# A change to a kernel

A Trainium2 kernel in raw Bass. Each change is traced through the code before it is run; then its result is given, and at the end why.

## The inputs

The reference program's inputs, by name, type and shape:

~~~text
x: float32 [16, 128, 256]
ctx_2048: float32 [16, 128, 256]
g_xattn: float32 [1]
g_ffn: float32 [1]
L0_xattn_Wq: float32 [512, 256]
L0_xattn_Wk: float32 [256, 64]
L0_xattn_Wv: float32 [256, 64]
L0_xattn_Wsk: float32 [256, 64]
L0_xattn_Wsv: float32 [256, 64]
L0_xattn_Wo: float32 [256, 256]
L0_ffn_Wq: float32 [256, 512]
L0_ffn_keys: float32 [4, 128, 2, 64]
L0_ffn_e_down: float32 [2048, 256]
L0_ffn_e_up: float32 [2048, 256]
~~~

## The kernel

This version passes the check below. Parts that the changes do not touch are left out, as marked.

~~~python
from contextlib import ExitStack
import numpy as np
import concourse.bass as bass
from concourse import mybir
F32 = mybir.dt.float32
BF16 = mybir.dt.bfloat16
U32 = mybir.dt.uint32
ALU = mybir.AluOpType
ACT = mybir.ActivationFunctionType
AX_X = mybir.AxisListType.X
B, T, HID = 16, 128, 256
KC = HID // 128
NH, NKV, D = 32, 8, 8
NP = NH // 2
W_SSM, W_ATT = 64, 32
QB = 64
K1, K2, K3 = 128, 128, 96
KALL = K1 + K2 + K3
A3_LO = T - K3
Q_PART = [0, 0, 0, 1, 1, 2]
K_RUNS = [(0, 3), (3, 2), (5, 1)]
R_QK = len(Q_PART) * D
R_ALIBI, N_ALIBI = R_QK, 3
R_MASK = R_ALIBI + N_ALIBI
R_MAX, N_MAX = R_MASK + QB, 2
ROWS = R_MAX + N_MAX
MASKED = -1e30
FH, FK, DK, NK, E = 4, 8, 64, 128, 2048
NI1 = E // NK
NPICK = FH * FK
NG = T // 4
EPS = 1e-5
STORES = 5 * 16
QK_DMAS = (len(Q_PART) + len(K_RUNS)) * 16
M_DMAS = N_MAX * 16
N_STREAM = 7
O_COLS = [0, (NP + N_STREAM - 1) * (D + 1)]
UP_MAX, UP_SPLIT = 4, 8
NFILL = 12
def past(i, n):
    return not isinstance(i, int) or i >= n
def program(nc, x, ctx_t, g, wq, wk, wv, wsk, wsv, wo, fwq, keys_t, down_t, up,
            c_ident, c_krows, c_qrows, c_iota2, c_iota1, c_ranks, out):
    st = ExitStack()
    with st:
        def sb(name, shape, dt=F32):
            return st.enter_context(nc.sbuf_tensor(name, shape, dt))
        def ps(name):
            return st.enter_context(nc.psum_tensor(name, [128, 512], F32))
        def sem(name):
            return st.enter_context(nc.semaphore(name))
        wq_sb = sb("wq_sb", [128, 2 * KC, HID])
        wk_sb = sb("wk_sb", [128, 2, KC, NKV * D])
        wv_sb = sb("wv_sb", [128, 2, KC, NKV * D])
        wo_sb = sb("wo_sb", [128, 2, HID])
        fwq_sb = sb("fwq_sb", [128, KC, 2 * FH * DK])
        keys_sb = sb("keys_sb", [128, FH, NK])
        down_sb = sb("down_sb", [128, KC, E])
        up_sb = sb("up_sb", [128, NI1, HID])
        ident = sb("ident", [128, 128])
        iota2 = sb("iota2", [128, NK, NG], BF16)
        iota1 = sb("iota1", [128, 4, NI1, NG], BF16)
        ranks = sb("ranks", [128, FK])
        gates = sb("gates", [128, 2])
        half_neg = sb("half_neg", [128, 1])
        x_in = sb("x_in", [128, HID])
        x_res = sb("x_res", [128, HID])
        ctx_sb = sb("ctx_sb", [128, KC, T])
        stats = sb("stats", [128, 6])
        mv = sb("mv", [128, 2])
# ... lines 71 to 74 left out
        qk_parts = sb("qk_parts", [128, 3, 3 * T], BF16)
        qk_rest = sb("qk_rest", [128, 3 * T])
        q_op = sb("q_op", [ROWS, NP, 2, 2 * QB], BF16)
        k_op = sb("k_op", [ROWS, NKV, KALL], BF16)
        v_sb = sb("v_sb", [128, 3, NKV + N_STREAM - 1, D + 1])
        m_neg = sb("m_neg", [128, NP, 2])
        mt_parts = sb("mt_parts", [2 * NP, N_MAX, 128], BF16)
        probs = sb("probs", [128, 2, 3, 512])
# ... lines 83 to 92 left out
        xn2_t = sb("xn2_t", [128, KC, T])
# ... lines 94 to 110 left out
        w_rest = sb("w_rest", [128, NG])
        hot2 = sb("hot2", [128, NK, NG], BF16)
        hot1 = sb("hot1", [128, 4 * NI1, NG], BF16)
        w_hot1 = sb("w_hot1", [128, 3, 4 * NI1, NG], BF16)
        hs = sb("hs", [128, NI1, T])
        act_t = sb("act_t", [128, NI1, T])
        y = sb("y", [128, HID])
        q_scratch = nc.dram_tensor("q_scratch", (3, D, NP, 2 * T), BF16, kind="Internal").ap()
        k_scratch = nc.dram_tensor("k_scratch", (3, D, NKV, KALL), BF16, kind="Internal").ap()
        score_ps = [ps("score_ps0"), ps("score_ps1")]
        o_ps = ps("o_ps")
        att_ps = ps("att_ps")
        h_ps = [ps("h_ps0"), ps("h_ps1")]
        c_ps = ps("c_ps")
        ffn_ps = ps("ffn_ps")
        coef_ps = [c_ps, h_ps[0], h_ps[1], c_ps]
        att_w_loaded = sem("att_w_loaded")
        ffn_w_loaded = sem("ffn_w_loaded")
        up_loaded = sem("up_loaded")
        x_loaded = sem("x_loaded")
        ctx_loaded = sem("ctx_loaded")
        res_loaded = sem("res_loaded")
# ... lines 133 to 144 left out
        qk_projected = sem("qk_projected")
        v_projected = sem("v_projected")
        v_ready = sem("v_ready")
        first_v_ready = sem("first_v_ready")
        hi_ready = sem("hi_ready")
        rest_ready = sem("rest_ready")
        mid_ready = sem("mid_ready")
        parts_ready = sem("parts_ready")
        max_filled = sem("max_filled")
# ... lines 154 to 157 left out
        exp_done = sem("exp_done")
        pv_done = sem("pv_done")
        o_normed = sem("o_normed")
# ... lines 161 to 172 left out
        sims_ready = sem("sims_ready")
        hot2_ready = sem("hot2_ready")
        hot1_ready = sem("hot1_ready")
        h_filled = sem("h_filled")
        hs_ready = sem("hs_ready")
        coef_filled = sem("coef_filled")
        act_ready = sem("act_ready")
# ... lines 180 to 184 left out
        def _(sp):
            def load(dst, src, s):
                sp.dma_start(dst, src).then_inc(s, 16)
# ... lines 188 to 211 left out
            def prefetch(i):
                sp.wait_ge(xn_ready, i)
                load(x_in[:, :], x[i, :, :], x_loaded)
                sp.wait_ge(v_projected, i)
                load(ctx_sb[:, :, :], ctx_t[i, :, :, :], ctx_loaded)
            def residual(i):
                sp.wait_ge(x2_ready, i)
                load(x_res[:, :], x[i, :, :], res_loaded)
            def maxima(i):
                sp.wait_ge(max_split, i + 1)
                for part in range(N_MAX):
                    row = R_MAX + part
                    load(q_op[row:row + 1, :, :, :].rearrange("r p b t -> r (p b) t"), mt_parts[:, part, :], max_loaded)
            def store(j):
                sp.wait_ge(y_ready, j + 1)
                sp.dma_start(out[j, :, :], y[:, :]).then_inc(out_stored, 16)
# ... lines 228 to 258 left out
        def _(pool):
            pool.memset(half_neg[:, :], -0.5).then_inc(setup_done, 1)
            pool.memset(v_sb[:, :, :, :], 1.0).then_inc(setup_done, 1)
            pool.wait_ge(setup_done, 1)
            def norm1(i):
                pool.wait_ge(var_ready, i + 1)
                pool.tensor_tensor(rstd[:, :], var_eps[:, :], half_neg[:, :], ALU.pow).then_inc(rstd_ready, 1)
            def norm2(i):
                pool.wait_ge(var2_ready, i + 1)
                pool.tensor_tensor(rstd2[:, :], var_eps2[:, :], half_neg[:, :], ALU.pow).then_inc(rstd2_ready, 1)
            norm1(0)
            with pool.Fori(1, B) as i:
                norm1(i)
                norm2(i - 1)
            norm2(B - 1)
        @block.scalar
        def _(act):
            act.wait_ge(att_w_loaded, 10 * 16)
            nc.scalar.mul(wq_sb[:, :, :], wq_sb[:, :, :], float(D) ** -0.5).then_inc(wq_scaled, 1)
            nc.scalar.activation(gates[:, :], gates[:, :], ACT.Tanh).then_inc(gates_ready, 1)
            act.wait_ge(setup_done, 2)
            def att_head(i):
                act.wait_ge(xn_transposed, i + 1)
                nc.scalar.copy(xn_t[:, :, :], att_ps[:, 0:KC * T].rearrange("p (k t) -> p k t", t=T)).then_inc(xn_t_ready, 1)
            def att_parts(i):
                act.wait_ge(qk_projected, i + 1)
                act.wait_ge(parts_stored, STORES * i)
                blocks = "p (h b q) -> p b h q"
                nc.scalar.copy(qk_parts[:, 0, 0:2 * T].rearrange("p (b h q) -> p b h q", b=2, h=2),
                               score_ps[0][:, 0:2 * T].rearrange(blocks, h=2, b=2))
                nc.scalar.copy(qk_parts[:, 0, 2 * T:3 * T], score_ps[0][:, 2 * T:3 * T]).then_inc(hi_ready, 1)
                act.wait_ge(v_projected, i + 1)
                v = score_ps[1][:, 0:3 * NKV * D].rearrange("p (n h d) -> p n h d", n=3, d=D)
                nc.scalar.copy(v_sb[:, 1, 0:NKV, 0:D], v[:, 1])
                nc.scalar.copy(v_sb[0:K3, 2, 0:NKV, 0:D], v[0:K3, 2]).then_inc(v_ready, 1)
                act.wait_ge(rest_ready, i + 1)
                nc.scalar.copy(qk_parts[:, 1, :], qk_rest[:, :]).then_inc(mid_ready, 1)
            def ffn_head(j):
                act.wait_ge(xn2_transposed, j + 1)
                nc.scalar.copy(xn2_t[:, :, :], ffn_ps[:, 0:KC * T].rearrange("p (k t) -> p k t", t=T)).then_inc(xn2_t_ready, 1)
            def ffn_sims(j):
                act.wait_ge(fq_projected, j + 1)
                nc.scalar.copy(fq_t[:, :, :], c_ps[:, :].rearrange("p (h t) -> p h t", t=T)).then_inc(fq_t_ready, 1)
                act.wait_ge(sims_filled, j + 1)
                for half in range(2):
                    nc.scalar.copy(sims[:, half], h_ps[half][:, :].rearrange("p (h n) -> p h n", n=NK)).then_inc(sims_ready, 1)
            def silus(j):
                for c in range(4):
                    act.wait_ge(h_filled, 4 * j + c + 1)
                    nc.scalar.activation(hs[:, 4 * c:4 * c + 4, :].rearrange("p a t -> p (a t)"), h_ps[c % 2][:, :],
                                         ACT.Silu).then_inc(hs_ready, 1)
            def exps(i):
                for c in range(4):
                    if c or past(i, 1):
                        act.wait_ge(pv_done, 4 * i + c - 1)
                    for s in range(3):
                        n = 3 * c + s
                        keys = K3 if s == 2 else 128
                        act.wait_ge(scores_filled, NFILL * i + n + 1)
                        nc.scalar.activation(probs[0:keys, c % 2, s, :], score_ps[n % 2][0:keys, :], ACT.Exp).then_inc(exp_done, 1)
            def att_tail(i):
                act.wait_ge(o_transposed, i + 1)
                src = att_ps[:, 0:2 * 128].rearrange("p (b h q) -> p h b q", b=2, h=2)
                nc.scalar.copy(o_t[:, :, :].rearrange("p h (b q) -> p h b q", b=2), src).then_inc(o_t_ready, 1)
            def batch(i, att, mid):
                if mid:
                    exps(i - 1)
                if att:
                    att_head(i)
                    att_parts(i)
                if mid:
                    att_tail(i - 1)
                    ffn_head(i - 1)
                    ffn_sims(i - 1)
                    silus(i - 1)
            batch(0, True, False)
            batch(1, True, True)
            with act.Fori(2, B) as i:
                batch(i, True, True)
            batch(B, False, True)
        @block.vector
        def _(dve):
            v = nc.vector
            steps = {"n": 0}
            def link(ins):
                steps["n"] += 1
                ins.then_inc(dve_step, 1)
                dve.wait_ge(dve_step, steps["n"])
            def restart():
                dve.sem_clear(dve_step)
                steps["n"] = 0
            def norm_stats(src, stats, mv, var_eps, var_sem):
                link(v.bn_stats(stats[:, :], src[:, :]))
                link(v.bn_aggr(mv[:, :], stats[:, :]))
                v.tensor_scalar_add(var_eps[:, :], mv[:, 1:2], EPS).then_inc(var_sem, 1)
            def norm_apply(src, mv, rstd, xn, sem):
                v.tensor_scalar(xn[:, :], src[:, :], mv[:, 0:1], rstd[:, 0:1], ALU.subtract, ALU.mult).then_inc(sem, 1)
            def att_parts(i):
                dve.wait_ge(hi_ready, i + 1)
                blocks, put = "p (h b q) -> p b h q", "p (b h q) -> p b h q"
                v.tensor_tensor(qk_rest[:, 0:2 * T].rearrange(put, b=2, h=2), score_ps[0][:, 0:2 * T].rearrange(blocks, h=2, b=2),
                                qk_parts[:, 0, 0:2 * T].rearrange(put, b=2, h=2), ALU.subtract)
                v.tensor_tensor(qk_rest[:, 2 * T:3 * T], score_ps[0][:, 2 * T:3 * T], qk_parts[:, 0, 2 * T:3 * T],
                                ALU.subtract).then_inc(rest_ready, 1)
                dve.wait_ge(mid_ready, i + 1)
                v.tensor_tensor(qk_parts[:, 2, :], qk_rest[:, :], qk_parts[:, 1, :], ALU.subtract).then_inc(parts_ready, 1)
            def first_v(upper):
                r = slice(64 * upper, 64 * upper + 64)
                src = score_ps[1][r, (1 - upper) * NKV * D:(2 - upper) * NKV * D]
                v.tensor_copy(v_sb[r, 0, 0:NKV, 0:D], src.rearrange("p (h d) -> p h d", d=D)).then_inc(first_v_ready, 1)
            def top(j, att):
                for half in range(2):
                    dve.wait_ge(sims_ready, 2 * j + half + 1)
                    if att:
                        first_v(half)
                    for h in range(FH):
                        last = v.max(top_s[:, half, h], sims[:, half, h])
                link(last)
                for half in range(2):
                    for h in range(FH):
                        last = v.max_index(top_i[:, half, h], top_s[:, half, h], sims[:, half, h])
                link(v.tensor_tensor(pair_s[:, :, :, :], top_s[:, 0].unsqueeze(3).broadcast_to([128, FH, FK, FK]),
                                     top_s[:, 1].unsqueeze(2).broadcast_to([128, FH, FK, FK]), ALU.add))
                v.tensor_copy(top_if[:, :, :], top_i[:, :, :, :].rearrange("p a h k -> p (a h) k"))
                for h in range(FH):
                    last = v.max(fin_s[:, h], pair_s[:, h].rearrange("p a b -> p (a b)"))
                link(last)
                for h in range(FH):
                    last = v.max_index(fin_i[:, h * FK:(h + 1) * FK], fin_s[:, h], pair_s[:, h].rearrange("p a b -> p (a b)"))
                link(last)
                v.tensor_scalar(rank12[:, 0, :], fin_i[:, :], 3, None, ALU.logical_shift_right)
                link(v.tensor_scalar(rank12[:, 1, :], fin_i[:, :], FK - 1, None, ALU.bitwise_and))
                link(v.tensor_tensor(hot_r[:, :, :],
                                     rank12[:, :, :].rearrange("p a n -> p (a n)").unsqueeze(2).broadcast_to([128, 2 * NPICK, FK]),
                                     ranks[:, :].unsqueeze(1).broadcast_to([128, 2 * NPICK, FK]), ALU.is_equal))
                link(v.tensor_tensor(val_r[:, :, :].rearrange("p (a k) r -> p a k r", k=FK),
                                     hot_r[:, :, :].rearrange("p (a k) r -> p a k r", k=FK),
                                     top_if[:, :, :].unsqueeze(2).broadcast_to([128, 2 * FH, FK, FK]), ALU.mult))
                link(v.tensor_reduce(pick_i[:, :, :].rearrange("p a n -> p (a n)"), val_r[:, :, :], AX_X, ALU.add))
                v.tensor_scalar(beyond[:, :], pick_i[:, 0, :], float(NI1), float(NK - 1), ALU.is_ge, ALU.mult)
                v.tensor_scalar(picks[:, 0, :], pick_i[:, 0, :], float(NI1 - 1), None, ALU.min)
                link(v.tensor_scalar(picks[:, 2, :], fin_s[:, :, :].rearrange("p h k -> p (h k)"), 0.0, None, ALU.max))
                link(v.tensor_tensor(picks[:, 1, :], pick_i[:, 1, :], beyond[:, :], ALU.max))
                link(v.transpose(picks_t[:, :, :].rearrange("p a g -> p (a g)"), picks[:, :, :].rearrange("p a n -> p (a n)")))
                v.tensor_copy(ib[:, :, :], picks_t[:, 0:2, :])
                link(v.tensor_copy(w_parts[:, 0, :], picks_t[:, 2, :]))
                link(v.tensor_tensor(w_rest[:, :], picks_t[:, 2, :], w_parts[:, 0, :], ALU.subtract))
                link(v.tensor_copy(w_parts[:, 1, :], w_rest[:, :]))
                link(v.tensor_tensor(w_parts[:, 2, :], w_rest[:, :], w_parts[:, 1, :], ALU.subtract))
            def one_hots(j):
                v.tensor_tensor(hot2[:, :, :], iota2[:, :, :], ib[:, 1, :].unsqueeze(1).broadcast_to([128, NK, NG]),
                                ALU.is_equal).then_inc(hot2_ready, 1)
                link(v.tensor_tensor(hot1[:, :, :], iota1[:, :, :, :].rearrange("p j a g -> p (j a) g"),
                                     ib[:, 0, :].unsqueeze(1).broadcast_to([128, 4 * NI1, NG]), ALU.is_equal))
                for part in range(3):
                    v.tensor_tensor(w_hot1[:, part], hot1[:, :, :],
                                    w_parts[:, part, :].unsqueeze(1).broadcast_to([128, 4 * NI1, NG]), ALU.mult).then_inc(hot1_ready, 1)
            def maxima(i, n):
                dve.wait_ge(max_filled, NFILL * i + n + 1)
                bank = score_ps[n % 2]
                if n < 4:
                    dst, src = m_neg[:, 4 * n:4 * n + 4, 0], bank[:, :].rearrange("p (a k) -> p a k", k=K1)
                else:
                    m = n - 4
                    dst = m_neg[:, 2 * m:2 * m + 2, 1]
                    src = bank[:, 0:2 * (K2 + K3)].rearrange("p (a k) -> p a k", k=K2 + K3)
                v.tensor_reduce(dst, src, AX_X, ALU.max, negate=True).then_inc(max_taken, 1)
            def max_parts(i):
                dve.wait_ge(max_transposed, i + 1)
                dve.wait_ge(max_loaded, M_DMAS * i)
                mt = att_ps[0:2 * NP, 2 * T:3 * T]
                link(v.tensor_copy(mt_parts[:, 0, :], mt))
                v.tensor_tensor(mt_parts[:, 1, :], mt, mt_parts[:, 0, :], ALU.subtract).then_inc(max_split, 1)
            def activations(k, c):
                dve.wait_ge(coef_filled, 4 * k + c + 1)
                if c == 0:
                    dve.wait_ge(hs_ready, 4 * k + 4)
                gs = slice(c * 8, c * 8 + 8)
                view = "p a (j g) -> p g j a"
                v.tensor_tensor(act_t[:, :, :].rearrange(view, j=4)[:, gs],
                                coef_ps[c][:, :].rearrange("p (g j a) -> p g j a", j=4, a=NI1),
                                hs[:, :, :].rearrange(view, j=4)[:, gs], ALU.mult).then_inc(act_ready, 1)
            def ffn_tail(k):
                dve.wait_ge(up_done, k + 1)
                v.scalar_tensor_tensor(out=y[:, :], in0=ffn_ps[:, HID:2 * HID], scalar=gates[:, 1:2], in1=x2_last[:, :],
                                       op0=ALU.mult, op1=ALU.add).then_inc(y_ready, 1)
            def att_normalise(i):
                dve.wait_ge(pv_done, 4 * i + 4)
                o = [o_ps[:, at:at + NP * (D + 1)].rearrange("p (n d) -> p n d", d=D + 1) for at in O_COLS]
                v.reciprocal(rden[:, 0], o[0][:, :, D])
                link(v.reciprocal(rden[:, 1], o[1][:, :, D]))
                for qb in range(2):
                    v.tensor_tensor(o_norm[:, qb], o[qb][:, :, 0:D], rden[:, qb].unsqueeze(2).broadcast_to([128, NP, D]),
                                    ALU.mult).then_inc(o_normed, 1)
            def att_residual(i):
                dve.wait_ge(wo_done, i + 1)
                dve.wait_ge(res_loaded, 16 * i + 16)
                v.scalar_tensor_tensor(out=x2[:, :], in0=att_ps[:, HID:2 * HID], scalar=gates[:, 0:1], in1=x_res[:, :],
                                       op0=ALU.mult, op1=ALU.add).then_inc(x2_ready, 1)
            def batch(i, att, mid, late, last):
                j, k = i - 1, i - 2
                if att:
                    dve.wait_ge(x_loaded, 16 * i + 16)
                    norm_stats(x_in, stats, mv, var_eps, var_ready)
                    dve.wait_ge(rstd_ready, i + 1)
                    if mid:
                        dve.wait_ge(xn_transposed, i)
                    norm_apply(x_in, mv, rstd, xn, xn_ready)
                if late:
                    one_hots(k)
                if last:
                    if not att:
                        dve.wait_ge(out_stored, 16 * (i - 3))
                    ffn_tail(i - 3)
                    dve.wait_ge(y_ready, i - 2)
                if late:
                    link(v.tensor_copy(x2_last[:, :], x2[:, :]))
                if mid:
                    att_normalise(j)
                if att:
                    att_parts(i)
                if mid:
                    att_residual(j)
                    dve.wait_ge(x2_ready, j + 1)
                    norm_stats(x2, stats2, mv2, var_eps2, var2_ready)
                if late:
                    activations(k, 0)
                if mid:
                    dve.wait_ge(rstd2_ready, j + 1)
                    if late:
                        dve.wait_ge(xn2_transposed, j)
                    norm_apply(x2, mv2, rstd2, xn2, xn2_ready)
                if late:
                    for c in range(1, 4):
                        activations(k, c)
                if att:
                    dve.wait_ge(v_projected, i + 1)
                    if not mid:
                        first_v(0)
                        first_v(1)
                if mid:
                    top(j, att)
                if att:
                    for n in range(NFILL):
                        maxima(i, n)
                    max_parts(i)
            dve.wait_ge(gates_ready, 1)
            batch(0, True, False, False, False)
            restart()
            dve.wait_ge(ffn_w_loaded, 6 * 16)
            batch(1, True, True, False, False)
            restart()
            batch(2, True, True, True, False)
            with dve.Fori(3, B) as i:
                restart()
                batch(i, True, True, True, True)
            restart()
            batch(B, False, True, True, True)
            batch(B + 1, False, False, True, True)
            batch(B + 2, False, False, False, True)
        @block.tensor
        def _(pe):
            mm = nc.tensor.matmul
            def att_head(i):
                pe.wait_ge(xn_ready, i + 1)
                if past(i, 2):
                    pe.wait_ge(o_t_ready, i - 1)
                for k in range(KC):
                    last = nc.tensor.transpose(att_ps[:, k * T:(k + 1) * T], xn[:, k * 128:(k + 1) * 128], ident[:, :])
                last.then_inc(xn_transposed, 1)
            def ffn_head(j):
                pe.wait_ge(xn2_ready, j + 1)
                for k in range(KC):
                    last = nc.tensor.transpose(ffn_ps[:, k * T:(k + 1) * T], xn2[:, k * 128:(k + 1) * 128], ident[:, :])
                last.then_inc(xn2_transposed, 1)
            def project(i):
                pe.wait_ge(ctx_loaded, 16 * i + 16)
                pe.wait_ge(xn_t_ready, i + 1)
                if past(i, 1):
                    pe.wait_ge(exp_done, NFILL * i)
                src = [ctx_sb, xn_t]
                for c in range(2):
                    for k in range(2 * KC):
                        mm(score_ps[0][:, c * T:(c + 1) * T], wq_sb[:, k, c * 128:(c + 1) * 128],
                           src[k // KC][:, k % KC, :], start=(k == 0), stop=(k == 2 * KC - 1))
                for a in range(2):
                    for k in range(KC):
                        last = mm(score_ps[0][64 * a:64 * a + 64, 2 * T:3 * T], wk_sb[:, a, k, :], src[a][:, k, :],
                                  start=(k == 0), stop=(k == KC - 1))
                last.then_inc(qk_projected, 1)
                n = NKV * D
                for slot, a, rows, lo, m in ((0, 1, 64, 0, 64), (1, 0, 0, 0, T), (2, 1, 0, A3_LO, K3)):
                    for k in range(KC):
                        last = mm(score_ps[1][rows:rows + m, slot * n:(slot + 1) * n], src[a][:, k, lo:lo + m],
                                  wv_sb[:, a, k, :], start=(k == 0), stop=(k == KC - 1))
                last.then_inc(v_projected, 1)
            def sub_keys(j, late):
                pe.wait_ge(xn2_t_ready, j + 1)
                if late:
                    pe.wait_ge(act_ready, 4 * j)
                for h in range(FH):
                    for k in range(KC):
                        last = mm(c_ps[:, h * T:(h + 1) * T], fwq_sb[:, k, h * 128:(h + 1) * 128], xn2_t[:, k, :],
                                  start=(k == 0), stop=(k == KC - 1))
                last.then_inc(fq_projected, 1)
                pe.wait_ge(fq_t_ready, j + 1)
                for h in range(FH):
                    for half in range(2):
                        r = slice(64 * half, 64 * half + 64)
                        last = mm(h_ps[half][:, h * NK:(h + 1) * NK], fq_t[r, h, :], keys_sb[r, h, :], start=True, stop=True)
                last.then_inc(sims_filled, 1)
            def hidden(j, c):
                if c < 2:
                    pe.wait_ge(sims_ready, 2 * j + c + 1)
                else:
                    pe.wait_ge(hs_ready, 4 * j + c - 1)
                for a in range(4):
                    for k in range(KC):
                        at = (4 * c + a) * NK
                        last = mm(h_ps[c % 2][:, a * T:(a + 1) * T], down_sb[:, k, at:at + NK], xn2_t[:, k, :],
                                  start=(k == 0), stop=(k == KC - 1))
                last.then_inc(h_filled, 1)
            def max_scores(i, n):
                if n == 0:
                    pe.wait_ge(operands_loaded, QK_DMAS * (i + 1))
                    pe.wait_ge(rest_ready, i + 1)
                elif n == 1:
                    pe.wait_ge(v_ready, i + 1)
                    pe.wait_ge(first_v_ready, 2 * i + 2)
                else:
                    pe.wait_ge(max_taken, NFILL * i + n - 1)
                qb = 0 if n < 4 else 1
                pairs = range(4 * n, 4 * n + 4) if n < 4 else range(2 * (n - 4), 2 * (n - 4) + 2)
                lo, width = (0, K1) if qb == 0 else (K1, K2 + K3)
                for at, p in enumerate(pairs):
                    last = mm(score_ps[n % 2][:, at * width:(at + 1) * width],
                              q_op[0:R_MAX, p, qb, :],
                              k_op[0:R_MAX, p // 2, lo:lo + width], start=True, stop=True)
                last.then_inc(max_filled, 1)
            def transpose_max(i):
                pe.wait_ge(max_taken, NFILL * i + NFILL)
                if past(i, 1):
                    pe.wait_ge(x2_ready, i)
                nc.tensor.transpose(att_ps[0:2 * NP, 2 * T:3 * T], m_neg[:, :, :].rearrange("p n b -> p (n b)"),
                                    ident[:, :]).then_inc(max_transposed, 1)
            def coefficients(j, c):
                if c == 0:
                    pe.wait_ge(hot2_ready, j + 1)
                    pe.wait_ge(hot1_ready, 3 * j + 3)
                elif c < 3:
                    pe.wait_ge(hs_ready, 4 * j + 2 + c)
                else:
                    pe.wait_ge(act_ready, 4 * j + 1)
                for gi in range(8):
                    gg = 8 * c + gi
                    for part in range(3):
                        last = mm(coef_ps[c][:, gi * 64:(gi + 1) * 64], hot2[:, :, gg], w_hot1[:, part, :, gg],
                                  start=(part == 0), stop=(part == 2))
                last.then_inc(coef_filled, 1)
            def scores(i, c, s):
                n = 3 * c + s
                if n == 0:
                    pe.wait_ge(max_loaded, M_DMAS * (i + 1))
                if n >= 2:
                    pe.wait_ge(exp_done, NFILL * i + n - 1)
                bank = score_ps[n % 2]
                for at in range(2):
                    kv = 2 * c + (at if s == 2 else s)
                    tile = 2 if s == 2 else at
                    qb = 0 if tile == 0 else 1
                    lo, keys = ((0, K1), (K1, K2), (K1 + K2, K3))[tile]
                    last = mm(bank[0:keys, at * 256:(at + 1) * 256], k_op[:, kv, lo:lo + keys],
                              q_op[:, 2 * kv:2 * kv + 2, qb, :], start=True, stop=True)
                last.then_inc(scores_filled, 1)
            def times_v(i, c):
                pe.wait_ge(exp_done, NFILL * i + 3 * c + 3)
                if c == 0 and past(i, 1):
                    pe.wait_ge(o_normed, 2 * i)
                for h in range(2):
                    kv = 2 * c + h
                    for pair in range(2):
                        p = 2 * kv + pair
                        cols = slice(pair * 128, pair * 128 + 128)
                        cols2 = slice(256 + pair * 128, 256 + pair * 128 + 128)
                        cols3 = slice(h * 256 + pair * 128, h * 256 + pair * 128 + 128)
                        w, n = D + 1, N_STREAM * (D + 1)
                        o0, o1 = (o_ps[:, at + p * w:at + p * w + n] for at in O_COLS)
                        v = v_sb[:, :, kv:kv + N_STREAM, :].rearrange("p t h d -> p t (h d)")
                        mm(o0, probs[:, c % 2, h, cols], v[:, 0], start=True, stop=True)
                        mm(o1, probs[:, c % 2, h, cols2], v[:, 1], start=True, stop=False)
                        last = mm(o1, probs[0:K3, c % 2, 2, cols3], v[0:K3, 2], start=False, stop=True)
                last.then_inc(pv_done, 1)
            def up_project(j, a):
                last = mm(ffn_ps[:, HID:2 * HID], act_t[:, a, :], up_sb[:, a, :], start=(a == 0), stop=(a == NI1 - 1))
                if a == NI1 - 1:
                    last.then_inc(up_done, 1)
            def att_tail(i):
                pe.wait_ge(o_normed, 2 * i + 2)
                for qb in range(2):
                    last = nc.tensor.transpose(att_ps[:, qb * 128:(qb + 1) * 128],
                                               o_norm[:, qb].rearrange("p n d -> p (n d)"), ident[:, :])
                last.then_inc(o_transposed, 1)
                pe.wait_ge(o_t_ready, i + 1)
                for h in range(2):
                    last = mm(att_ps[:, HID:2 * HID], o_t[:, h, :], wo_sb[:, h, :], start=(h == 0), stop=(h == 1))
                last.then_inc(wo_done, 1)
            def batch(i, att, mid, late, last):
                j, k = i - 1, i - 2
                rest = list(range(UP_SPLIT, NI1)) if last else []
                for c in range(5):
                    if mid and c < 4:
                        for s in range(3):
                            scores(j, c, s)
                    for a in rest[2 * c:2 * c + 2]:
                        up_project(i - 3, a)
                    if mid and c:
                        times_v(j, c - 1)
                if att:
                    att_head(i)
                    project(i)
                if mid:
                    att_tail(j)
                if late:
                    for c in range(4):
                        coefficients(k, c)
                if mid:
                    ffn_head(j)
                    sub_keys(j, late)
                    for c in range(3):
                        hidden(j, c)
                if late:
                    pe.wait_ge(act_ready, 4 * k + 4)
                for n in range(NFILL):
                    if att:
                        max_scores(i, n)
                    if late and n % 2 and n // 2 < UP_MAX:
                        up_project(k, n // 2)
                if att:
                    transpose_max(i)
                if mid:
                    hidden(j, 3)
                if late:
                    for a in range(UP_MAX, UP_SPLIT):
                        up_project(k, a)
            pe.wait_ge(att_w_loaded, 10 * 16)
            pe.wait_ge(wq_scaled, 1)
            pe.wait_ge(setup_done, 2)
            batch(0, True, False, False, False)
            pe.wait_ge(ffn_w_loaded, 6 * 16)
            batch(1, True, True, False, False)
            pe.wait_ge(up_loaded, 16)
            batch(2, True, True, True, False)
            with pe.Fori(3, B) as i:
                batch(i, True, True, True, True)
            batch(B, False, True, True, True)
            batch(B + 1, False, False, True, True)
            batch(B + 2, False, False, False, True)
def constants():
    bf = np.dtype("bfloat16")
    keys = np.concatenate([np.arange(QB), np.arange(QB), np.arange(T), np.arange(A3_LO, T)])
    window = np.concatenate([np.full(QB, W_SSM), np.full(QB, W_ATT), np.full(K2, W_SSM), np.full(K3, W_ATT)])
    first = np.concatenate([np.zeros(K1), np.full(K2 + K3, QB)])
    delta = first[None, :] + np.arange(QB)[:, None] - keys[None, :]
    krows = np.concatenate([
# ... lines 723 to 727 left out
    slope = np.power(np.float32(2.0), (-8.0 * np.arange(NH, dtype=np.float32) / NH).astype(np.float32)).astype(np.float32)
    rest, parts = slope, []
    for _ in range(N_ALIBI):
        parts.append(rest.astype(bf))
        rest = rest - parts[-1].astype(np.float32)
# ... lines 733 to 745 left out
def kernel(x, ctx_2048, g_xattn, g_ffn, L0_xattn_Wq, L0_xattn_Wk, L0_xattn_Wv, L0_xattn_Wsk, L0_xattn_Wsv,
# ... lines 747 to 767 left out
    for name, v in arrays.items():
        arrays[name] = v = np.ascontiguousarray(v)
        aps.append(nc.dram_tensor(name, v.shape, mybir.dt.from_np(v.dtype), kind="ExternalInput").ap())
    aps.append(nc.dram_tensor("out", (B, T, HID), F32, kind="ExternalOutput").ap())
# ... lines 772 to 775 left out
~~~

## The check

Each version is built for the chip and then run in the instruction-level simulator with its race detector on. The run must end, and the outputs must be finite and agree with the reference within bounds. A version can fail by a data race, a semaphore race, a deadlock, NaN or inf, wrong values, a read of memory that it has not written, or a refusal by the build. The simulator fills memory that was never written with NaN and refuses most reads of bytes that still belong to an earlier tile. The race detector takes semaphore waits and drains, with what follows from them, as order. Queue order serves between TensorE's matmuls and transposes, except in the row-tile case below; on another engine it does not order a compute instruction's write after an earlier compute instruction's read, whatever the distance. It also counts as data races, when nothing orders them, two engines on one PSUM bank and 32-partition quadrant, reads included; two matmuls from different row tiles of one tiling mode into one bank and quadrant; and two Pool instructions in which different Q7 cores both read or both write the same 16 partitions, the cores being counted from each operand's start partition. A wait on an engine's compute instruction covers its earlier compute instructions. Most reads of SBUF or PSUM bytes last written under another tensor's name are refused, padding included.

## Change 1, to the kernel above

~~~diff
--- before.py
+++ after.py
@@ -35,7 +35,7 @@
 M_DMAS = N_MAX * 16
 N_STREAM = 7
 O_COLS = [0, (NP + N_STREAM - 1) * (D + 1)]
-UP_MAX, UP_SPLIT = 4, 8
+UP_QUERY, UP_SIMS, UP_MAX, UP_SPLIT = 2, 3, 7, 12
 NFILL = 12
 def past(i, n):
     return not isinstance(i, int) or i >= n
@@ -123,7 +123,7 @@
         h_ps = [ps("h_ps0"), ps("h_ps1")]
         c_ps = ps("c_ps")
         ffn_ps = ps("ffn_ps")
-        coef_ps = [c_ps, h_ps[0], h_ps[1], c_ps]
+        coef_ps = [h_ps[0], h_ps[1], c_ps, h_ps[0]]
         att_w_loaded = sem("att_w_loaded")
         ffn_w_loaded = sem("ffn_w_loaded")
         up_loaded = sem("up_loaded")
@@ -280,19 +280,21 @@
             def att_head(i):
                 act.wait_ge(xn_transposed, i + 1)
                 nc.scalar.copy(xn_t[:, :, :], att_ps[:, 0:KC * T].rearrange("p (k t) -> p k t", t=T)).then_inc(xn_t_ready, 1)
-            def att_parts(i):
+            def att_parts(i, mid):
                 act.wait_ge(qk_projected, i + 1)
                 act.wait_ge(parts_stored, STORES * i)
                 blocks = "p (h b q) -> p b h q"
                 nc.scalar.copy(qk_parts[:, 0, 0:2 * T].rearrange("p (b h q) -> p b h q", b=2, h=2),
                                score_ps[0][:, 0:2 * T].rearrange(blocks, h=2, b=2))
                 nc.scalar.copy(qk_parts[:, 0, 2 * T:3 * T], score_ps[0][:, 2 * T:3 * T]).then_inc(hi_ready, 1)
+                if mid:
+                    att_tail(i - 1)
+                act.wait_ge(rest_ready, i + 1)
+                nc.scalar.copy(qk_parts[:, 1, :], qk_rest[:, :]).then_inc(mid_ready, 1)
                 act.wait_ge(v_projected, i + 1)
                 v = score_ps[1][:, 0:3 * NKV * D].rearrange("p (n h d) -> p n h d", n=3, d=D)
                 nc.scalar.copy(v_sb[:, 1, 0:NKV, 0:D], v[:, 1])
                 nc.scalar.copy(v_sb[0:K3, 2, 0:NKV, 0:D], v[0:K3, 2]).then_inc(v_ready, 1)
-                act.wait_ge(rest_ready, i + 1)
-                nc.scalar.copy(qk_parts[:, 1, :], qk_rest[:, :]).then_inc(mid_ready, 1)
             def ffn_head(j):
                 act.wait_ge(xn2_transposed, j + 1)
                 nc.scalar.copy(xn2_t[:, :, :], ffn_ps[:, 0:KC * T].rearrange("p (k t) -> p k t", t=T)).then_inc(xn2_t_ready, 1)
@@ -325,9 +327,10 @@
                     exps(i - 1)
                 if att:
                     att_head(i)
-                    att_parts(i)
-                if mid:
-                    att_tail(i - 1)
+                    att_parts(i, mid)
+                if mid:
+                    if not att:
+                        att_tail(i - 1)
                     ffn_head(i - 1)
                     ffn_sims(i - 1)
                     silus(i - 1)
@@ -366,11 +369,8 @@
                 r = slice(64 * upper, 64 * upper + 64)
                 src = score_ps[1][r, (1 - upper) * NKV * D:(2 - upper) * NKV * D]
                 v.tensor_copy(v_sb[r, 0, 0:NKV, 0:D], src.rearrange("p (h d) -> p h d", d=D)).then_inc(first_v_ready, 1)
-            def top(j, att):
+            def top(j):
                 for half in range(2):
-                    dve.wait_ge(sims_ready, 2 * j + half + 1)
-                    if att:
-                        first_v(half)
                     for h in range(FH):
                         last = v.max(top_s[:, half, h], sims[:, half, h])
                 link(last)
@@ -463,8 +463,13 @@
                     dve.wait_ge(rstd_ready, i + 1)
                     if mid:
                         dve.wait_ge(xn_transposed, i)
+                    if late:
+                        dve.wait_ge(sims_ready, 2 * k + 2)
                     norm_apply(x_in, mv, rstd, xn, xn_ready)
                 if late:
+                    if not att:
+                        dve.wait_ge(sims_ready, 2 * k + 2)
+                    top(k)
                     one_hots(k)
                 if last:
                     if not att:
@@ -493,12 +498,8 @@
                         activations(k, c)
                 if att:
                     dve.wait_ge(v_projected, i + 1)
-                    if not mid:
-                        first_v(0)
-                        first_v(1)
-                if mid:
-                    top(j, att)
-                if att:
+                    first_v(0)
+                    first_v(1)
                     for n in range(NFILL):
                         maxima(i, n)
                     max_parts(i)
@@ -519,7 +520,7 @@
         @block.tensor
         def _(pe):
             mm = nc.tensor.matmul
-            def att_head(i):
+            def transpose_xn(i):
                 pe.wait_ge(xn_ready, i + 1)
                 if past(i, 2):
                     pe.wait_ge(o_t_ready, i - 1)
@@ -552,32 +553,36 @@
                         last = mm(score_ps[1][rows:rows + m, slot * n:(slot + 1) * n], src[a][:, k, lo:lo + m],
                                   wv_sb[:, a, k, :], start=(k == 0), stop=(k == KC - 1))
                 last.then_inc(v_projected, 1)
-            def sub_keys(j, late):
+            def query(j, late):
                 pe.wait_ge(xn2_t_ready, j + 1)
                 if late:
-                    pe.wait_ge(act_ready, 4 * j)
+                    pe.wait_ge(act_ready, 4 * j - 1)
                 for h in range(FH):
                     for k in range(KC):
                         last = mm(c_ps[:, h * T:(h + 1) * T], fwq_sb[:, k, h * 128:(h + 1) * 128], xn2_t[:, k, :],
                                   start=(k == 0), stop=(k == KC - 1))
                 last.then_inc(fq_projected, 1)
+            def sub_keys(j, late):
                 pe.wait_ge(fq_t_ready, j + 1)
+                if late:
+                    pe.wait_ge(act_ready, 4 * j)
                 for h in range(FH):
                     for half in range(2):
                         r = slice(64 * half, 64 * half + 64)
                         last = mm(h_ps[half][:, h * NK:(h + 1) * NK], fq_t[r, h, :], keys_sb[r, h, :], start=True, stop=True)
                 last.then_inc(sims_filled, 1)
-            def hidden(j, c):
-                if c < 2:
-                    pe.wait_ge(sims_ready, 2 * j + c + 1)
-                else:
-                    pe.wait_ge(hs_ready, 4 * j + c - 1)
-                for a in range(4):
-                    for k in range(KC):
-                        at = (4 * c + a) * NK
-                        last = mm(h_ps[c % 2][:, a * T:(a + 1) * T], down_sb[:, k, at:at + NK], xn2_t[:, k, :],
-                                  start=(k == 0), stop=(k == KC - 1))
-                last.then_inc(h_filled, 1)
+            def hidden(j, a):
+                c = a // 4
+                if a == 4 * c:
+                    if c < 2:
+                        pe.wait_ge(sims_ready, 2 * j + c + 1)
+                    else:
+                        pe.wait_ge(hs_ready, 4 * j + c - 1)
+                for k in range(KC):
+                    last = mm(h_ps[c % 2][:, a % 4 * T:(a % 4 + 1) * T], down_sb[:, k, a * NK:(a + 1) * NK],
+                              xn2_t[:, k, :], start=(k == 0), stop=(k == KC - 1))
+                if a == 4 * c + 3:
+                    last.then_inc(h_filled, 1)
             def max_scores(i, n):
                 if n == 0:
                     pe.wait_ge(operands_loaded, QK_DMAS * (i + 1))
@@ -605,9 +610,8 @@
                 if c == 0:
                     pe.wait_ge(hot2_ready, j + 1)
                     pe.wait_ge(hot1_ready, 3 * j + 3)
-                elif c < 3:
-                    pe.wait_ge(hs_ready, 4 * j + 2 + c)
-                else:
+                    pe.wait_ge(hs_ready, 4 * j + 4)
+                elif c == 3:
                     pe.wait_ge(act_ready, 4 * j + 1)
                 for gi in range(8):
                     gg = 8 * c + gi
@@ -615,8 +619,8 @@
                         last = mm(coef_ps[c][:, gi * 64:(gi + 1) * 64], hot2[:, :, gg], w_hot1[:, part, :, gg],
                                   start=(part == 0), stop=(part == 2))
                 last.then_inc(coef_filled, 1)
-            def scores(i, c, s):
-                n = 3 * c + s
+            def scores(i, n):
+                c, s = n // 3, n % 3
                 if n == 0:
                     pe.wait_ge(max_loaded, M_DMAS * (i + 1))
                 if n >= 2:
@@ -630,73 +634,92 @@
                     last = mm(bank[0:keys, at * 256:(at + 1) * 256], k_op[:, kv, lo:lo + keys],
                               q_op[:, 2 * kv:2 * kv + 2, qb, :], start=True, stop=True)
                 last.then_inc(scores_filled, 1)
-            def times_v(i, c):
-                pe.wait_ge(exp_done, NFILL * i + 3 * c + 3)
-                if c == 0 and past(i, 1):
-                    pe.wait_ge(o_normed, 2 * i)
-                for h in range(2):
-                    kv = 2 * c + h
-                    for pair in range(2):
-                        p = 2 * kv + pair
-                        cols = slice(pair * 128, pair * 128 + 128)
-                        cols2 = slice(256 + pair * 128, 256 + pair * 128 + 128)
-                        cols3 = slice(h * 256 + pair * 128, h * 256 + pair * 128 + 128)
-                        w, n = D + 1, N_STREAM * (D + 1)
-                        o0, o1 = (o_ps[:, at + p * w:at + p * w + n] for at in O_COLS)
-                        v = v_sb[:, :, kv:kv + N_STREAM, :].rearrange("p t h d -> p t (h d)")
-                        mm(o0, probs[:, c % 2, h, cols], v[:, 0], start=True, stop=True)
-                        mm(o1, probs[:, c % 2, h, cols2], v[:, 1], start=True, stop=False)
-                        last = mm(o1, probs[0:K3, c % 2, 2, cols3], v[0:K3, 2], start=False, stop=True)
-                last.then_inc(pv_done, 1)
+            def times_v(i, c, h):
+                if h == 0:
+                    pe.wait_ge(exp_done, NFILL * i + 3 * c + 3)
+                    if c == 0 and past(i, 1):
+                        pe.wait_ge(o_normed, 2 * i)
+                kv = 2 * c + h
+                for pair in range(2):
+                    p = 2 * kv + pair
+                    cols = slice(pair * 128, pair * 128 + 128)
+                    cols2 = slice(256 + pair * 128, 256 + pair * 128 + 128)
+                    cols3 = slice(h * 256 + pair * 128, h * 256 + pair * 128 + 128)
+                    w, n = D + 1, N_STREAM * (D + 1)
+                    o0, o1 = (o_ps[:, at + p * w:at + p * w + n] for at in O_COLS)
+                    v = v_sb[:, :, kv:kv + N_STREAM, :].rearrange("p t h d -> p t (h d)")
+                    mm(o0, probs[:, c % 2, h, cols], v[:, 0], start=True, stop=True)
+                    mm(o1, probs[:, c % 2, h, cols2], v[:, 1], start=True, stop=False)
+                    last = mm(o1, probs[0:K3, c % 2, 2, cols3], v[0:K3, 2], start=False, stop=True)
+                if h == 1:
+                    last.then_inc(pv_done, 1)
             def up_project(j, a):
                 last = mm(ffn_ps[:, HID:2 * HID], act_t[:, a, :], up_sb[:, a, :], start=(a == 0), stop=(a == NI1 - 1))
                 if a == NI1 - 1:
                     last.then_inc(up_done, 1)
-            def att_tail(i):
+            def transpose_o(i):
                 pe.wait_ge(o_normed, 2 * i + 2)
                 for qb in range(2):
                     last = nc.tensor.transpose(att_ps[:, qb * 128:(qb + 1) * 128],
                                                o_norm[:, qb].rearrange("p n d -> p (n d)"), ident[:, :])
                 last.then_inc(o_transposed, 1)
+            def project_o(i):
                 pe.wait_ge(o_t_ready, i + 1)
                 for h in range(2):
                     last = mm(att_ps[:, HID:2 * HID], o_t[:, h, :], wo_sb[:, h, :], start=(h == 0), stop=(h == 1))
                 last.then_inc(wo_done, 1)
             def batch(i, att, mid, late, last):
                 j, k = i - 1, i - 2
-                rest = list(range(UP_SPLIT, NI1)) if last else []
-                for c in range(5):
-                    if mid and c < 4:
-                        for s in range(3):
-                            scores(j, c, s)
-                    for a in rest[2 * c:2 * c + 2]:
-                        up_project(i - 3, a)
-                    if mid and c:
-                        times_v(j, c - 1)
+                for n in range(NFILL + 3):
+                    if mid and n < NFILL:
+                        scores(j, n)
+                    if last and 0 < n <= NI1 - UP_SPLIT:
+                        up_project(i - 3, UP_SPLIT + n - 1)
+                    if att and n == NFILL:
+                        transpose_xn(i)
+                    if mid and n // 3 and n % 3:
+                        times_v(j, n // 3 - 1, n % 3 - 1)
                 if att:
-                    att_head(i)
                     project(i)
                 if mid:
-                    att_tail(j)
-                if late:
-                    for c in range(4):
-                        coefficients(k, c)
+                    transpose_o(j)
+                if late:
+                    coefficients(k, 0)
+                if mid:
+                    project_o(j)
+                if late:
+                    coefficients(k, 1)
+                    coefficients(k, 2)
                 if mid:
                     ffn_head(j)
+                if late:
+                    coefficients(k, 3)
+                if mid:
+                    query(j, late)
+                if late:
+                    pe.wait_ge(act_ready, 4 * k + 4)
+                    for a in range(UP_QUERY):
+                        up_project(k, a)
+                if mid:
                     sub_keys(j, late)
-                    for c in range(3):
-                        hidden(j, c)
-                if late:
-                    pe.wait_ge(act_ready, 4 * k + 4)
+                if late:
+                    for a in range(UP_QUERY, UP_SIMS):
+                        up_project(k, a)
+                if mid:
+                    for a in range(8):
+                        hidden(j, a)
                 for n in range(NFILL):
                     if att:
                         max_scores(i, n)
-                    if late and n % 2 and n // 2 < UP_MAX:
-                        up_project(k, n // 2)
+                    if mid and n < 4:
+                        hidden(j, 8 + n)
+                    if late and n >= 4 and n % 2 and UP_SIMS + (n - 4) // 2 < UP_MAX:
+                        up_project(k, UP_SIMS + (n - 4) // 2)
                 if att:
                     transpose_max(i)
                 if mid:
-                    hidden(j, 3)
+                    for a in range(12, NI1):
+                        hidden(j, a)
                 if late:
                     for a in range(UP_MAX, UP_SPLIT):
                         up_project(k, a)
~~~

### Trace

**Step 1. The diff by hunk.**
- Constants: `UP_QUERY, UP_SIMS, UP_MAX, UP_SPLIT = 2, 3, 7, 12`.
- `coef_ps` becomes h0, h1, c, h0.
- ScalarE `att_parts(i, mid)`: `att_tail(i - 1)` and the `mid_ready` copy now precede the two `v_sb` copies out of `score_ps[1]`.
- ScalarE `batch`: `att_tail` is called separately only without `att`.
- VectorE `top(j)`: loses its `sims_ready` waits and `first_v`; it now runs as `top(k)` one batch later.
- VectorE `batch`: a `sims_ready` wait before `norm_apply`; `first_v(0)`, `first_v(1)` always follow the `v_projected` wait.
- TensorE: `transpose_xn` moves into the score loop; `query`/`sub_keys` are split; `hidden` goes by tile `a`; `coefficients` gets new waits; `times_v` is split by `h`; `att_tail` is split; the batch order is new.

**Step 2. Up-projection tiles.** Does each `a` run once? Tiles 0 and 1 follow `query`, and 2 follows `sub_keys`. In the max loop n = 5, 7, 9, 11 gives 3, 4, 5, 6. Then come 7 to 11, and in the next batch n = 1..4 gives 12..15. `ffn_head(j)` clears bits in `ffn_ps`, but it precedes tile 0 and follows tile 15 of the earlier group. The ScalarE read of `ffn_ps` is closed by `pe.wait_ge(xn2_t_ready, j + 1)` in `query`, and the VectorE read in `ffn_tail` lies before the `xn2_ready` increment. In batch B+1, without `ffn_head`, `act_ready, 4 * k + 4` covers it.

**Step 3. Coefficient banks.** Coefficients 0 and 1 write h0 and h1, last read by the silus of k: closed by `hs_ready, 4 * j + 4`. Coefficient 2 writes `c_ps`, whose query copy PE awaited through `fq_t_ready`. Coefficient 3 writes h0 again after `act_ready, 4 * j + 1`. `query(j)` needs coefficient 2 of j-1 consumed: 4(j-1)+3 = 4j-1, the number written. `sub_keys` waits for 4j. The four slices agree.

**Step 4. `sims` lives longer.** Could ScalarE write sims of j while `top(k)` still reads sims of k? The write follows `sims_filled, j + 1`, PE reaches that after `act_ready, 4 * j`, and VectorE raises that in `activations(k, 3)`, after `top(k)`. For batch 2: k = 0, act_ready 4, sims_filled 2. At the end, B+1 runs `top(15)` with `sims_ready, 32`, after ScalarE's batch(B). No overlap.

**Step 5. Split `times_v`.** The call runs at n = 3(c+1)+1+h, so chunk 0 runs at n = 4, 5. Exps chunk 2 needs `pv_done` 4i+1; `scores` n = 8 needs exp 7, the first of chunk 2. The count is raised at n = 5, ahead of it. Chunk 3 runs at n = 13, 14. No cycle. Within `o_ps` the matmul order is unchanged, and the interleaved ones use other banks.

**Step 6. `att_ps` order.** `transpose_xn(i)` at n = 12 needs `xn_ready` i+1, raised at the head of VectorE batch i, after its reads of `att_ps` in batch i-1; `o_t_ready, i - 1` covers ScalarE's. `transpose_o(j)` follows `project(i)`, which waited for `xn_t_ready`. ScalarE's early `att_tail` needs `o_transposed`, which needs `o_normed`; VectorE does `att_normalise(j)` before `att_parts(i)`. `coefficients(k, 0)` needs hot1, made earlier in that VectorE batch. No cycle.

**Step 7. The two readers of `score_ps[1]`.** ScalarE reads it by `nc.scalar.copy(v_sb[:, 1, 0:NKV, 0:D], v[:, 1])`, partitions 0-127, and by the K3 copy, partitions 0-95. VectorE reads it in `first_v`, partitions 0-63 and then 64-127. All are in one 2 KiB bank. Which wait keeps the engines apart?

Before the change, batch 0 had VectorE wait for `mid_ready`, raised after both v copies on ScalarE's queue, so those copies were covered. In later batches `first_v(half)` came after `sims_ready`, also raised after the v copies. Now `mid_ready` is raised first, and only then does ScalarE wait for `v_projected` and copy v.

By hand, batch 0: ScalarE does the hi copies, waits `rest_ready` 1, copies mid (mid_ready 1), waits `v_projected` 1, copies v slot 1, copies v slot 2 (v_ready 1). VectorE waits `mid_ready` 1, does one subtraction into `qk_parts[:, 2]`, waits `v_projected` 1, and runs `first_v(0)`, `first_v(1)`. `v_projected` comes from PE and orders both engines only after the matmuls. `v_ready` is awaited on PE alone, in `max_scores` n = 1, after which nothing reaches VectorE before `first_v`. So the two reads of one bank and its quadrants are unordered.

**Step 8. Does a later batch restore order by a longer path?** For i = 3, VectorE's last waits before `first_v` are `wo_done`, `res_loaded`, `rstd2_ready`, `xn2_transposed, j`, `coef_filled` up to 4k+4, and `v_projected`. `wo_done` rests on `o_t_ready`, which ScalarE raises before the v copies. `coefficients(k, 3)` precedes `query`, the first PE point that waits for a ScalarE instruction after those copies (`xn2_t_ready`). `hs_ready, 4 * k + 4` belongs to the previous batch. No path exists in a middle trip either; batch 0 has none of these anyway.

**Step 9. Is read against read a fault?** The Trainium skill's PSUM page says that two different engines on one bank and quadrant at once raise a collision, ScalarE reads against VectorE reads included, and that colliding reads return wrong data. The check counts unordered reads of that kind as a data race. The destinations differ (`v_sb` slot 0 against slots 1 and 2), so only the source bank conflicts.

**Step 10. Remaining places.** `hot2`, `hot1` and `w_hot1` are rewritten after VectorE has awaited `coef_filled` of the previous group. `top`'s scratch buffers are separated by linked steps. The SP lines left out in part do not bear on the pair in step 7. New operands are the old ones in new order; no allocation grows.

**Step 11. Weighing.** Bank reuse, counts and loop order close. One fault remains, met in batch 0 and repeated: ScalarE's v copies and VectorE's `first_v` share `score_ps[1]` with no ordering, since `mid_ready` moved ahead of the copies. The absence of order holds on every schedule, so the detector should report a PSUM bank conflict before any value is compared.

Verdict before the run: it fails with a data race (chance of passing: 4 in 100).

### Result

The version failed with a data race.

~~~text
PsumBankConflict: PSUM bank conflict (core 0): DVE READ(score_ps1) and the earlier Activation READ(score_ps1) both use PSUM bank 1, partitions 0-31, and nothing orders them: the earlier instruction is Activation instruction #8 and engine DVE is only synchronized with Activation instructions through #6.
Prior Instruction I-270 : ACT TensorCopy out=[dt.float32@v_sb_set+252:[[378, 96], [9, 8], [1, 8]]] in=[dt.float32@score_ps1_set+128:[[512, 96], [1, 64]]]  update:S[v_ready]++1
Current Instruction I-495 : DVE TensorCopy wait:S[v_projected]>=1 out=[dt.float32@v_sb_set:[[378, 64], [9, 8], [1, 8]]] in=[dt.float32@score_ps1_set+64:[[512, 64], [1, 64]]]  update:S[first_v_ready]++1
~~~

## Trying a fix

Step 7 found this fault: Activation #8 is the K3 copy out of `score_ps[1]`, while `mid_ready`, now raised by #6, is VectorE's latest synchronisation. `first_v` conflicts on partitions 0-31. The repair must make VectorE await `v_ready` before `first_v` in every batch, keeping ScalarE's new order.

~~~diff
--- before.py
+++ after.py
@@ -499,4 +499,5 @@
                 if att:
                     dve.wait_ge(v_projected, i + 1)
+                    dve.wait_ge(v_ready, i + 1)
                     first_v(0)
                     first_v(1)
~~~

`v_ready` reaches i + 1 at the second v copy and covers the first, so both reads end before `first_v`. ScalarE needs `rest_ready`, `v_projected` and, from batch 1, `o_transposed`; all come without `first_v`, so no cycle closes. Its next increment follows the next `rest_ready`, after this wait, so the count is safe. The remaining risk is a later fault hidden by the batch 0 failure, perhaps in the reordered coefficient banks or left-out SP lines. Chance of passing: 88 in 100.

The patched version passed the check.

The run confirms that the added `dve.wait_ge(v_ready, i + 1)` cures the fault and that no fault behind it stopped the check; the patched version was not run on a chip. The order of the change stays. Only the overlap of `first_v` with the v copies is given up, which the shared bank rules out where their quadrants meet. The `v_projected` wait kept beside it is now implied by ScalarE's own wait.

## Why change 1 failed

The rule that decides is that two engines may not use one PSUM bank and quadrant unordered, reads included; it stands in the check and in the Trainium skill's PSUM page. Before the change, `mid_ready` followed both v copies on ScalarE's queue and so ordered them before `first_v`. On a chip the run would risk error 1004 and wrong values wherever the two reads overlap (not run).

The trace in hindsight. Step 7 decided it, and step 9 applied the right rule. Step 8 is loosely false at "batch 0 has none of these anyway": of the waits it lists, batch 0 does have `v_projected`; the others are absent, so its conclusion stands. Recounted, the tile, bank, semaphore and chunk numbers of steps 2 to 6 agree with the code. Step 10's remark on SP rested on left-out lines. The failing run settles batch 0; it stopped before the same race could show in a later batch. The trace named no second fault, and the patched version's pass agrees with steps 2 to 6 in the simulator.

To carry over. When an engine's semaphore increment is moved ahead of its PSUM reads or writes, check every other engine that reads or writes the same bank and quadrant: a wait by each of two engines on the matmuls that filled the bank does not order those two against each other.
